# A change to a kernel

A Trainium2 kernel in raw Bass. Each change is traced through the code before it is run; then its result is given, and at the end why.

## The inputs

The reference program's inputs, by name, type and shape:

~~~text
L0_attn_x: float32 [4, 512, 128]
L0_attn_wq: float32 [1024, 128]
L0_attn_bq: float32 [1024]
L0_attn_wk: float32 [1024, 128]
L0_attn_bk: float32 [1024]
L0_attn_wv: float32 [1024, 128]
L0_attn_bv: float32 [1024]
L0_attn_wo: float32 [128, 1024]
L0_attn_bo: float32 [128]
L0_ffn_keys: float32 [16, 128]
L0_ffn_w1: float32 [16, 512, 128]
L0_ffn_b1: float32 [16, 512]
L0_ffn_w2: float32 [16, 128, 512]
L0_ffn_b2: float32 [16, 128]
L0_ffn_rw: float32 [16, 128]
L0_ffn_rb: float32 [16]
L0_c: float32 [4, 128]
L0_wmod: float32 [128, 768]
~~~

## The kernel

This version passes the check below. Parts that the changes do not touch are left out, as marked.

~~~python
import concourse.bass as bass
from concourse import mybir
from contextlib import ExitStack
B, S, E = 4, 512, 128
H, DH = 16, 64
HP = H * DH // 128
TOK = B * S
NT = TOK // 128
QT = S // 128
NX, F, TOPK = 16, 512, 4
FT = F // 128
UNITS = HP * B
WS = 16.0
SCORE_SCALE = DH ** -0.5
EPS = 1e-5
NEG = -1.0e30
FAR = 3.0e38
def adaln_block(nc, x, c_t, wmod, w_qkv, b_qk, bv_rows, wo_t, bo_rows, keys_t, rw_t, rb_row, w1_t, b1_t, w2_t, b2,
                cos_sin, causal, identity, out):
    f32, f16 = mybir.dt.float32, mybir.dt.float16
    ALU = mybir.AluOpType
    ACT = mybir.ActivationFunctionType
    AX = mybir.AxisListType
    ds = bass.ds
    with ExitStack() as ctx:
        def sb(name, shape, dt=f32):
            return ctx.enter_context(nc.sbuf_tensor(name, shape, dt))
        def sem(name):
            return ctx.enter_context(nc.semaphore(name))
        x_tok = sb("x_tok", [128, NT, E])
# ... lines 31 to 33 left out
        xn = big[:, UNITS * S - NT * E:UNITS * S].rearrange("p (t e) -> p t e", t=NT)
        h_f32 = sb("h_f32", [128, TOK])
        h_hi = sb("h_hi", [128, TOK], f16)
        h_lo = sb("h_lo", [128, TOK], f16)
        w_hi = sb("w_hi", [128, 3, 1024], f16)
        w_lo = sb("w_lo", [128, 3, 1024], f16)
        wo_sb = sb("wo_sb", [128, HP, E])
        ident = sb("ident", [128, 128])
# ... lines 42 to 52 left out
        mod_t = sb("mod_t", [128, 4, B])
# ... lines 54 to 56 left out
        stats = sb("stats", [128, NT, 6])
        mv = sb("mv", [128, NT, 2])
        var_e = sb("var_e", [128, NT])
        rstd = sb("rstd", [128, NT])
        half = sb("half", [128, NT])
        raw = [sb(f"raw{m}", [128, S]) for m in range(2)]
        rot_c = [sb(f"rot_c{m}", [128, S]) for m in range(2)]
        rot_s = [sb(f"rot_s{m}", [128, S]) for m in range(2)]
        rot = [sb(f"rot{m}", [128, S]) for m in range(2)]
        ot = sb("ot", [128, HP * S])
        qk = ot[:, :].bitcast(f16).rearrange("p (h m b s) -> p h m b s", h=2, m=2, b=B)
        qk_hi = [[qk[:, 0, m, b, :] for b in range(B)] for m in range(2)]
        qk_lo = [[qk[:, 1, m, b, :] for b in range(B)] for m in range(2)]
        p_sb = [[sb(f"p_sb{s}{a}", [128, S]) for a in range(2)] for s in range(QT)]
        pt_sb = [[sb(f"pt_sb{s}{a}", [128, S]) for a in range(2)] for s in range(2)]
        row_max = [sb(f"row_max{v}", [128, 2 * QT]) for v in range(2)]
        row_sum = [sb(f"row_sum{v}", [128, 2 * QT]) for v in range(2)]
        row_inv = sb("row_inv", [128, QT, 2])
# ... lines 75 to 81 stand in the diff
        k_neg = sb("k_neg", [128, NX])
        ones = sb("ones", [128, 128])
        minus = sb("minus", [128, NX])
        rb_sb = sb("rb_sb", [1, NX])
        logit = sb("logit", [128, NT, NX + 4])
        taken = sb("taken", [128, NT, NX + 4])
        top = sb("top", [128, NT, 8])
        gates = sb("gates", [128, NT, NX])
        gsum = sb("gsum", [128, NT])
        gates_t = sb("gates_t", [NX, TOK])
        b2_sb = sb("b2_sb", [NX, E])
        b1_sb = sb("b1_sb", [128, NX, FT])
        b1_now = [sb(f"b1_now{w}", [128, FT]) for w in range(2)]
        ws_col = sb("ws_col", [128, 1])
        acc = ot[:, 0:NT * E].rearrange("p (t e) -> p t e", t=NT)
        at = [0]
        def carve(cols, dt=f32):
            words = cols if dt == f32 else cols // 2
            ap = big[:, at[0]:at[0] + words]
            at[0] += words
            return ap if dt == f32 else ap.bitcast(dt)
# ... lines 103 to 112 stand in the diff
        ld_x, ld_c, ld_w, ld_k, ld_b = sem("ld_x"), sem("ld_c"), sem("ld_w"), sem("ld_k"), sem("ld_b")
        consts, silu_e, silu_v, mod_mm, mod_ev = sem("consts"), sem("silu_e"), sem("silu_v"), sem("mod_mm"), sem("mod_ev")
        split_hi, split_lo = sem("split_hi"), sem("split_lo")
        dve_own = sem("dve_own")
        ln_var, ln_rstd, ln_xn, ln_tr, ln_f32, ln_hi, ln_lo = (sem(n) for n in (
            "ln_var", "ln_rstd", "ln_xn", "ln_tr", "ln_f32", "ln_hi", "ln_lo"))
        v_mm, v_ev = sem("v_mm"), sem("v_ev")
        proj_mm, raw_done, bias_here, swapped, sin_done, cos_done, rot_sum, qk_hi_done, qk_lo_done = (sem(n) for n in (
            "proj_mm", "raw_done", "bias_here", "swapped", "sin_done", "cos_done", "rot_sum", "qk_hi_done", "qk_lo_done"))
        score_mm, masked, exp_done, pt_mm, pt_a, pt_b, pv_mm, o_ev = (sem(n) for n in (
            "score_mm", "masked", "exp_done", "pt_mm", "pt_a", "pt_b", "pv_mm", "o_ev"))
        ot_mm, wo_mm, wo_ev = sem("ot_mm"), sem("wo_mm"), sem("wo_ev")
        ot_ev = [sem("ot_ev0"), sem("ot_ev1")]
        sq_done, kw_done, logit_mm, logit_ev, shifted, gexp, gates_done, gt_mm, gt_ev, b2_mm, acc_set = (
            sem(n) for n in ("sq_done", "kw_done", "logit_mm", "logit_ev", "shifted", "gexp", "gates_done",
                             "gt_mm", "gt_ev", "b2_mm", "acc_set"))
        wx_ld = [sem("wx_ld0"), sem("wx_ld1")]
        wx_split, wx_own = sem("wx_split"), sem("wx_own")
        up_mm, gelu_done, g_hi_a, g_split, down_mm, weigh, acc_add = (sem(n) for n in (
# ... lines 132 to 138 stand in the diff
            return (hp, g // QT, g % QT) if g >= 0 else (hp - 1, B + g // QT, g % QT)
        LAG = 3
        def ahead(hp, b):
            return (hp, b + 2) if b + 2 < B else (hp + 1, b + 2 - B)
        block = ctx.enter_context(nc.Block())
        @block.sync
        def _(sp):
            sp.dma_start(x_tok[:, :, :], x.rearrange("(t p) e -> p t e", p=128)).then_inc(ld_x, 16)
            sp.dma_start(ident[:, :], identity).then_inc(ld_c, 16)
            sp.dma_start(c_col[:, :], c_t).then_inc(ld_c, 16)
            sp.dma_start(wm[:, :, :], wmod.rearrange("p (m e) -> p m e", m=6)).then_inc(ld_c, 16)
            sp.dma_start(w_raw, w_qkv).then_inc(ld_w, 16)
            sp.dma_start(wo_sb[:, :, :], wo_t.rearrange("p (g e) -> p g e", g=HP)).then_inc(ld_w, 16)
            sp.dma_start(bv_b[:, :], bv_rows).then_inc(ld_b, 16)
            sp.dma_start(rope[:, :, :], cos_sin).then_inc(ld_b, 16)
            sp.dma_start(bqk[:, :, :], b_qk).then_inc(ld_b, 16)
            sp.dma_start(mask[:, :], causal).then_inc(ld_b, 16)
            sp.dma_start(bo_b[:, :], bo_rows).then_inc(ld_b, 16)
            sp.dma_start(k_t[:, :], keys_t).then_inc(ld_k, 16)
            sp.dma_start(rw_sb[:, :], rw_t).then_inc(ld_k, 16)
# ... lines 159 to 166 stand in the diff
                for e in range(2):
                    sp.wait_ge(wx_split, pair * 2 + (e - 1))
                    sp.dma_start(wx_raw[e][:, 0:F], w1_t[ds(pair * 2 + e, 1), :, :].squeeze(0)).then_inc(wx_ld[e], 16)
                    sp.dma_start(wx_raw[e][:, F:2 * F], w2_t[ds(pair * 2 + e, 1), :, :].squeeze(0)).then_inc(wx_ld[e], 16)
            for b in range(B):
                sp.wait_ge(fin, b + 1)
                sp.dma_start(out[b * S:(b + 1) * S, :].rearrange("(t p) e -> p t e", p=128),
                             acc[:, b * QT:(b + 1) * QT, :]).then_inc(stored, 16)
            sp.wait_ge(stored, 16 * B)
        @block.tensor
        def _(pe):
            mm = nc.tensor.matmul
            def three(dst, a_hi, a_lo, b_hi, b_lo, first=True, last=True):
                mm(dst, a_hi, b_hi, start=first, stop=False)
                mm(dst, a_hi, b_lo, start=False, stop=False)
                return mm(dst, a_lo, b_hi, start=False, stop=last)
            pe.wait_ge(ld_c, 48)
            pe.wait_ge(silu_v, 1)
            for n, m in enumerate((0, 1, 3, 4)):
                last = mm(bank[0][:, n * B:(n + 1) * B], wm[:, m, :], silu_c[:, :], start=True, stop=True)
            last.then_inc(mod_mm, 1)
            for n, m in enumerate((2, 5)):
# ... lines 189 to 201 stand in the diff
                for i in range(QT):
                    for part in range(2):
                        k = 2 * i + part
                        if not first:
                            pe.wait_ge(v_ev, b * 8 + (k - 7))
                        rows = ds(b * S + i * 128, 128)
                        cols = slice(part * 512, part * 512 + 512)
                        three(bank[k][:, :], h_hi[:, rows], h_lo[:, rows], w_hi[:, 2, cols], w_lo[:, 2, cols]).then_inc(v_mm, 1)
            pe.wait_ge(gate_ev, 2)
            values_in(0, first=True)
            with pe.Fori(1, B) as b:
                values_in(b)
            def project(hp, b, m):
# ... lines 215 to 217 left out
                toks = slice(b * S, (b + 1) * S)
                cols = ds(hp * 128, 128)
                three(bank[0][:, :], w_hi[:, m, cols], w_lo[:, m, cols], h_hi[:, toks], h_lo[:, toks]).then_inc(proj_mm, 1)
            def scores(hp, b, i):
# ... lines 222 to 229 left out
                for k, (q_part, k_part) in enumerate(parts):
                    for a in range(2):
                        rows = slice(a * 64, a * 64 + 64)
                        last = mm(bank[4 + (i % 2) * 2 + a][:, 0:n], q_part[0][v][rows, i * 128:(i + 1) * 128],
                                  k_part[1][v][rows, 0:n], start=k == 0, stop=k == 2)
                        if k == 2:
                            last.then_inc(score_mm, 1)
            def transposes(hp, b, i):
                u = hp * B + b
                g = u * QT + i
                for a in range(2):
# ... lines 241 to 243 left out
                    for j in range(i + 1):
                        last = nc.tensor.transpose(bank[2 + a][:, j * 128:(j + 1) * 128],
                                                   p_sb[i][a][:, j * 128:(j + 1) * 128], ident[:, :])
                    last.then_inc(pt_mm, 1)
            def values(hp, b, i):
# ... lines 249 to 254 left out
                for a in range(2):
                    for j in range(i + 1):
                        last = mm(bank[1][:, i * 128 + a * 64:i * 128 + a * 64 + 64],
# ... lines 258 to 260 left out
                last.then_inc(pv_mm, 1)
# ... lines 262 to 273 left out
            pe.wait_ge(v_ev, 2 * NT)
# ... lines 275 to 281 left out
            for i in range(QT - LAG, QT):
                transposes(HP - 1, B - 1, i)
                values(HP - 1, B - 1, i - 1)
            values(HP - 1, B - 1, QT - 1)
            pe.wait_ge(o_ev, UNITS)
            def out_transposes(n):
                b, hp = divmod(n, HP)
                if n >= 4:
                    pe.wait_ge(ot_ev[n % 2], (n - 4) // 2 + 1)
                for i in range(QT):
                    last = nc.tensor.transpose(bank[n % 4][:, i * 128:(i + 1) * 128], vo[:, hp, b, i, :], ident[:, :])
                last.then_inc(ot_mm, 1)
            def out_product(n):
                b, hp = divmod(n, HP)
                pe.wait_ge(ot_ev[n % 2], n // 2 + 1)
                if hp == 0 and b >= 2:
                    pe.wait_ge(wo_ev, b - 1)
                for i in range(QT):
                    toks = slice(i * 128, (i + 1) * 128)
# ... lines 301 to 337 stand in the diff
                if tb == 0:
                    pe.wait_ge(wx_split, e + 1)
                for f in range(FT):
                    if not (isinstance(n, int) and n == 0):
                        pe.wait_ge(gelu_done, n * FT + (f + 1 - FT))
                    cols = slice(f * 128, (f + 1) * 128)
                    three(bank[f][:, :], wx_hi[w][:, cols], wx_lo[w][:, cols], h_hi[:, toks], h_lo[:, toks]).then_inc(up_mm, 1)
            def down(e, w, tb):
                n = e * B + tb
                v = tb % 2
                pe.wait_ge(g_split, n * FT + FT)
                pe.wait_ge(g_hi_a, n * 2 + 2)
                if not (isinstance(n, int) and n < 2):
                    pe.wait_ge(weigh, n - 1)
                for i in range(QT):
                    toks = slice(i * 128, (i + 1) * 128)
                    for f in range(FT):
                        cols = slice(F + f * 128, F + (f + 1) * 128)
                        last = three(bank[4 + v][:, toks], g_hi[v][f][:, toks], g_lo[v][f][:, toks],
                                     wx_hi[w][:, cols], wx_lo[w][:, cols], first=f == 0, last=f == FT - 1)
                last.then_inc(down_mm, 1)
# ... lines 359 to 372 stand in the diff
            down(NX - 1, 1, B - 1)
        @block.scalar
        def _(act):
            act.wait_ge(ld_c, 48)
            nc.scalar.activation(c_tmp[:, :], c_col[:, :], ACT.Exp, scale=-1.0).then_inc(silu_e, 1)
# ... lines 378 to 389 stand in the diff
            def fetch_bias(hp):
                nc.scalar.activation(bqk_now[:, :], bqk[:, :, ds(hp, 1)].squeeze(2), ACT.Copy).then_inc(bias_here, 1)
            def unscale(hp, b, m):
                u = hp * B + b
# ... lines 394 to 396 left out
                act.wait_ge(proj_mm, u * 2 + (m + 1))
                nc.scalar.activation(raw[m][:, :], bank[0][:, :], ACT.Identity, bias=bqk_now[:, m:m + 1],
                                     scale=1.0 / WS).then_inc(raw_done, 1)
            def exps(hp, b, i):
                n = (i + 1) * 128
                for a in range(2):
                    k = 2 * i + a
                    act.wait_ge(masked, (hp * B + b) * 8 + (k + 1))
                    nc.scalar.activation(p_sb[i][a][:, 0:n], p_sb[i][a][:, 0:n], ACT.Exp,
                                         bias=row_max[b % 2][:, k:k + 1], scale=-1.0,
                                         accum_out=row_sum[b % 2][:, k:k + 1]).then_inc(exp_done, 1)
            def evacuate(hp, b, i):
                act.wait_ge(pt_mm, ((hp * B + b) * QT + i) * 2 + 1)
                n = (i + 1) * 128
                nc.scalar.activation(pt_sb[i % 2][0][:, 0:n], bank[2][:, 0:n], ACT.Copy).then_inc(pt_a, 1)
            def group(hp, first=False, final=False):
                for b in range(B):
                    for i in range(QT):
                        exps(hp, b, i)
                        if not (first and b == 0 and i < LAG):
# ... lines 417 to 423 left out
                        if i == 1 and not (first and b == 0) and not (final and b == B - 1):
# ... lines 425 to 430 left out
                    qk_round(0, b, m)
            group(0, first=True)
            with act.Fori(1, HP - 1) as hp:
                group(hp)
# ... lines 435 to 455 stand in the diff
                if tb == 0:
                    act.wait_ge(ld_k, 80)
                    nc.scalar.activation(b1_now[w][:, :], b1_sb[:, ds(e, 1), :].squeeze(1), ACT.Copy).then_inc(b1_here, 1)
                    act.wait_ge(b1_here, e + 1)
                for f in range(FT):
# ... lines 461 to 463 left out
                    nc.scalar.activation(g_f32[v][f], bank[f][:, :], ACT.Gelu,
                                         bias=b1_now[w][:, f:f + 1], scale=1.0 / WS).then_inc(gelu_done, 1)
                for f in range(2):
# ... lines 467 to 469 left out
                    nc.scalar.activation(g_hi[v][f], g_f32[v][f], ACT.Copy).then_inc(g_hi_a, 1)
            def expert_pair(pair, last=False):
                for w in range(2):
                    for tb in range(B):
                        hidden(pair * 2 + w, w, tb)
                        if tb == 0 and w == 0 and not (isinstance(pair, int) and pair == 0):
# ... lines 476 to 482 stand in the diff
                expert_pair(pair)
            expert_pair(NX // 2 - 1, last=True)
        @block.vector
        def _(dve):
            own = [0]
            def step(ins):
                own[0] += 1
                ins.then_inc(dve_own, 1)
                dve.wait_ge(dve_own, own[0])
            v = nc.vector
            v.memset(ones[:, :], 1.0).then_inc(consts, 1)
            v.memset(minus[:, :], -1.0).then_inc(consts, 1)
            v.memset(half[:, :], -0.5).then_inc(consts, 1)
            v.memset(ws_col[:, :], WS).then_inc(consts, 1)
            v.memset(logit[:, :, NX:NX + 4], -FAR).then_inc(consts, 1)
            dve.wait_ge(silu_e, 1)
            step(v.tensor_scalar_add(c_tmp[:, :], c_tmp[:, :], 1.0))
# ... lines 500 to 541 stand in the diff
                step(v.tensor_copy(gate[:, :, :], src))
                step(v.tensor_scalar(sign_t[:, :, :], gate[:, :, :], 0.0, 2.0, ALU.is_ge, ALU.mult))
                step(v.scalar_tensor_tensor(gate[:, :, :], gate[:, :, :], -1.0, gate[:, :, :], ALU.mult, ALU.max))
                step(v.tensor_scalar_max(gate[:, :, :], gate[:, :, :], 0.25))
                v.scalar_tensor_tensor(gate[:, :, :], sign_t[:, :, :], -1.0, gate[:, :, :], ALU.add, ALU.mult).then_inc(gate_ev, 1)
            for m in range(3):
                dve.wait_ge(split_hi, m + 1)
                v.scalar_tensor_tensor(w_lo[:, m, :], w_raw[:, m * 1024:(m + 1) * 1024], WS, w_hi[:, m, :],
                                       ALU.mult, ALU.subtract).then_inc(split_lo, 1)
            dve.wait_ge(ld_b, 80)
            dve.wait_ge(split_lo, 3)
            dve.wait_ge(ln_xn, B)
            big_v = big[:, :].rearrange("p (g r) -> p g r", g=HP)
            with dve.Fori(0, B) as b:
                for i in range(QT):
                    for part in range(2):
                        dve.wait_ge(v_mm, b * 8 + (2 * i + part + 1))
                        v.scalar_tensor_tensor(
                            big_v[:, part * 4:part * 4 + 4, ds(b * S + i * 128, 128)],
                            bank[2 * i + part][:, :].rearrange("p (g d) -> p g d", g=4), 1.0 / WS,
                            bv_b[:, part * 512:part * 512 + 512].rearrange("p (g d) -> p g d", g=4),
                            ALU.mult, ALU.add).then_inc(v_ev, 1)
            neighbours = [p ^ 1 for p in range(32)]
            def rotate(hp, b, m):
# ... lines 566 to 570 left out
                v.stream_shuffle(rot_s[m][:, :], raw[m][:, :], neighbours).then_inc(swapped, 1)
                dve.wait_ge(swapped, n + 1)
                v.tensor_tensor(rot_s[m][:, :], rot_s[m][:, :], rope[:, 1, :], ALU.mult).then_inc(sin_done, 1)
# ... lines 574 to 582 left out
            def evacuate(hp, b, i):
                dve.wait_ge(pt_mm, ((hp * B + b) * QT + i) * 2 + 2)
                n = (i + 1) * 128
                v.tensor_copy(pt_sb[i % 2][1][:, 0:n], bank[3][:, 0:n]).then_inc(pt_b, 1)
            def invert(hp, b):
                u = hp * B + b
                dve.wait_ge(exp_done, u * 8 + 8)
                v.reciprocal(row_inv[:, :, :], row_sum[b % 2][:, :].rearrange("p (i a) -> p i a", a=2)).then_inc(o_ev_inv, 1)
            def output(hp, b):
# ... lines 592 to 594 left out
                v.tensor_tensor(big[:, ds(hp * (B * S) + b * S, S)].rearrange("p (i a d) -> p i a d", i=QT, a=2),
                                bank[1][:, :].rearrange("p (i a d) -> p i a d", i=QT, a=2),
                                row_inv[:, :, :].unsqueeze(3).broadcast_to([128, QT, 2, DH]), ALU.mult).then_inc(o_ev, 1)
            def group(hp, first=False, final=False):
                for b in range(B):
                    for i in range(QT):
                        if i == 0 and not (first and b < 2):
                            output(*before(hp, b, 0, 2 * QT)[:2])
                        mask_and_max(hp, b, i)
                        if i == 2 and not (first and b == 0):
# ... lines 605 to 607 left out
                        if not (first and b == 0 and i < LAG):
# ... lines 609 to 612 left out
            group(0, first=True)
            with dve.Fori(1, HP - 1) as hp:
                group(hp)
            group(HP - 1, final=True)
            output(HP - 1, B - 2)
            for i in range(QT - LAG, QT):
# ... lines 619 to 630 stand in the diff
                tiles = x_tok[:, b * QT:(b + 1) * QT, :]
                step(v.scalar_tensor_tensor(mid, bank[4 + b % 2][:, :].rearrange("p (i e) -> p i e", i=QT), 0.0,
# ... lines 633 to 673 stand in the diff
                if not (isinstance(n, int) and n < 2):
                    dve.wait_ge(down_mm, n - 1)
                for f in (2, 3, 0, 1):
                    if f < 2:
# ... lines 678 to 682 left out
                    v.tensor_tensor(g_lo[w][f], g_f32[w][f], g_hi[w][f], ALU.subtract).then_inc(g_split, 1)
            def weigh_output(e, tb):
# ... lines 685 to 688 left out
                v.tensor_tensor(weighted[tb % 2].rearrange("p (i e) -> p i e", i=QT),
                                bank[4 + tb % 2][:, :].rearrange("p (i e) -> p i e", i=QT),
                                gates[:, tb * QT:(tb + 1) * QT, ds(e, 1)].broadcast_to([128, QT, E]),
                                ALU.mult).then_inc(weigh, 1)
# ... lines 693 to 701 stand in the diff
                expert(e)
            weigh_output(NX - 1, B - 1)
            for b in range(B):
                tiles = acc[:, b * QT:(b + 1) * QT, :]
                dve.wait_ge(acc_add, B * (NX - 1) + b + 1)
                step(v.tensor_tensor(tiles, tiles, gate_b[:, b, :].unsqueeze(1).broadcast_to([128, QT, E]), ALU.mult))
                v.tensor_tensor(tiles, tiles, x_tok[:, b * QT:(b + 1) * QT, :], ALU.add).then_inc(fin, 1)
# ... lines 709 to 718 stand in the diff
                    pool.wait_ge(rot_sum, n - 1)
                pool.wait_ge(raw_done, n + 1)
                g.tensor_tensor(rot_c[m][:, :], raw[m][:, :], rope[:, 0, :], ALU.mult).then_inc(cos_done, 1)
                pool.wait_ge(cos_done, n + 1)
                pool.wait_ge(sin_done, n + 1)
                if not (isinstance(n, int) and n < 2):
                    pool.wait_ge(qk_lo_done, n - 1)
# ... lines 726 to 732 stand in the diff
                    rotated(0, b, m)
            with pool.Fori(1, HP) as hp:
# ... lines 735 to 741 stand in the diff
                    pool.wait_ge(wx_split, e)
                pool.wait_ge(wx_ld[w], (e - w) * 16 + 32)
                g.tensor_tensor(wx_f32, wx_raw[w], ws_col[:, 0:1].broadcast_to([128, 2 * F]), ALU.mult).then_inc(wx_own, 1)
                pool.wait_ge(wx_own, e + 1)
                pool.wait_ge(wx_hi_done, e + 1)
                g.tensor_tensor(wx_lo[w], wx_f32, wx_hi[w], ALU.subtract).then_inc(wx_split, 1)
            def gather(e, tb):
                n = e * B + tb
                pool.wait_ge(weigh, n + 1)
# ... lines 751 to 759 stand in the diff
                    split_weights(pair * 2 + w, w)
                    for tb in range(B):
                        gather(pair * 2 + w - 1, tb)
            for tb in range(B):
                gather(NX - 1, tb)
# ... lines 765 to 809 left out
~~~

## The check

Each version is built for the chip and then run in the instruction-level simulator with its race detector on. The run must end, and the outputs must be finite and agree with the reference within bounds. A version can fail by a data race, a semaphore race, a deadlock, NaN or inf, wrong values, a read of memory that it has not written, or a refusal by the build. The simulator fills memory that was never written with NaN and refuses most reads of bytes that still belong to an earlier tile.

## Change 1, to the kernel above

~~~diff
--- before.py
+++ after.py
@@ -75,7 +75,7 @@
         waited = sb("waited", [128, QT + 2])
         ot_t = [pt_sb[n // 2][n % 2] for n in range(4)]
         o_mid = [sb(f"o_mid{v}", [128, S]) for v in range(2)]
-        h_sq = rot_c[0]
+        h_sq = rot_c + rot_s
         k_t = sb("k_t", [128, NX])
         k_w = sb("k_w", [128, NX])
         rw_sb = sb("rw_sb", [128, NX])
@@ -103,10 +103,10 @@
         g_f32 = [[carve(S) for _ in range(FT)] for _ in range(2)]
         g_hi = [[carve(S, f16) for _ in range(FT)] for _ in range(2)]
         g_lo = [[carve(S, f16) for _ in range(FT)] for _ in range(2)]
-        wx_raw = [carve(2 * F) for _ in range(2)]
-        wx_f32 = carve(2 * F)
-        wx_hi = [carve(2 * F, f16) for _ in range(2)]
-        wx_lo = [carve(2 * F, f16) for _ in range(2)]
+        wx_raw = [w_hi[:, 0:2, :].rearrange("p m e -> p (m e)").bitcast(f32), carve(2 * F)]
+        wx_f32 = w_lo[:, 0:2, :].rearrange("p m e -> p (m e)").bitcast(f32)
+        wx_hi = [w_hi[:, 2, :], carve(2 * F, f16)]
+        wx_lo = [w_lo[:, 2, :], carve(2 * F, f16)]
         weighted = [carve(S) for _ in range(2)]
         assert at[0] <= UNITS * S - NT * E
         bank = [ctx.enter_context(nc.psum_tensor(f"bank{n}", [128, 512], f32)) for n in range(8)]
@@ -132,7 +132,7 @@
             "up_mm", "gelu_done", "g_hi_a", "g_split", "down_mm", "weigh", "acc_add"))
         wx_hi_done, b1_here = sem("wx_hi_done"), sem("b1_here")
         o_ev_inv, kw_own, g_hi_v = sem("o_ev_inv"), sem("kw_own"), sem("g_hi_v")
-        gate_ev = sem("gate_ev")
+        gate_ev, b2_ws = sem("gate_ev"), sem("b2_ws")
         fin, stored = sem("fin"), sem("stored")
         def before(hp, b, i, back):
             g = (b * QT + i) - back
@@ -159,8 +159,11 @@
             sp.dma_start(rb_sb[:, :], rb_row).then_inc(ld_k, 16)
             sp.dma_start(b2_sb[:, :], b2).then_inc(ld_k, 16)
             sp.dma_start(b1_sb[:, :, :], b1_t).then_inc(ld_k, 16)
-            sp.wait_ge(ot_mm, B * HP)
             for e in range(2):
+                if e == 0:
+                    sp.wait_ge(proj_mm, 2 * UNITS)
+                else:
+                    sp.wait_ge(ot_mm, B * HP)
                 sp.dma_start(wx_raw[e][:, 0:F], w1_t[e, :, :]).then_inc(wx_ld[e], 16)
                 sp.dma_start(wx_raw[e][:, F:2 * F], w2_t[e, :, :]).then_inc(wx_ld[e], 16)
             with sp.Fori(1, NX // 2) as pair:
@@ -189,13 +192,16 @@
                 for b in range(B):
                     last = mm(bank[1 + n][:, b * E:(b + 1) * E], silu_b[:, b, :], wm[:, m, :], start=True, stop=True)
                 last.then_inc(mod_mm, 1)
-            def ln_transposes(ln):
-                for b in range(B):
-                    pe.wait_ge(ln_xn, ln * B + b + 1)
-                    for i in range(QT):
-                        last = nc.tensor.transpose(bank[4 + b][:, i * 128:(i + 1) * 128], xn[:, b * QT + i, :], ident[:, :])
-                    last.then_inc(ln_tr, 1)
-            ln_transposes(0)
+            def ln_transposes(ln, b):
+                pe.wait_ge(ln_xn, ln * B + b + 1)
+                if ln == 1 and b:
+                    pe.wait_ge(ln_f32, B + b)
+                for i in range(QT):
+                    last = nc.tensor.transpose(bank[6 if ln else 4 + b][:, i * 128:(i + 1) * 128],
+                                               xn[:, b * QT + i, :], ident[:, :])
+                last.then_inc(ln_tr, 1)
+            for b in range(B):
+                ln_transposes(0, b)
             pe.wait_ge(ln_lo, B)
             pe.wait_ge(split_lo, 3)
             def values_in(b, first=False):
@@ -301,37 +307,49 @@
                     last = mm(bank[4 + b % 2][:, toks], ot_t[n % 4][:, toks], wo_sb[:, hp, :],
                               start=hp == 0 and i == 0, stop=hp == HP - 1, skip_group_check=True)
                 last.then_inc(wo_mm, 1)
-            for n in range(B * HP):
-                out_transposes(n)
-                if n >= 2:
-                    out_product(n - 2)
+            def logits(b):
+                pe.wait_ge(kw_done, 1)
+                pe.wait_ge(ln_f32, B + b + 1)
+                pe.wait_ge(sq_done, b + 1)
+                for t in range(b * QT, (b + 1) * QT):
+                    dst = bank[7][:, t * NX:(t + 1) * NX]
+                    own = slice((t % QT) * 128, (t % QT + 1) * 128)
+                    mm(dst, h_f32[:, t * 128:(t + 1) * 128], k_w[:, :], start=True, stop=False)
+                    mm(dst, h_sq[b][:, own], minus[:, :], start=False, stop=False)
+                    mm(dst, ones[:, :], k_neg[:, :], start=False, stop=False)
+                    last = mm(dst, ones[0:1, :], rb_sb[0:1, :], start=False, stop=True)
+                last.then_inc(logit_mm, 1)
+            def gate_transposes(b):
+                pe.wait_ge(gates_done, b + 1)
+                if b:
+                    pe.wait_ge(gt_ev, b)
+                for i in range(QT):
+                    last = nc.tensor.transpose(bank[6][0:NX, i * 128:(i + 1) * 128], gates[:, b * QT + i, :], ident[:, :])
+                last.then_inc(gt_mm, 1)
+            def output_bias(b):
+                pe.wait_ge(gt_ev, b + 1)
+                if b:
+                    pe.wait_ge(acc_set, b)
+                else:
+                    pe.wait_ge(b2_ws, 1)
+                    pe.wait_ge(shifted, B)
+                for i in range(QT):
+                    t = b * QT + i
+                    last = mm(bank[7][:, i * 128:(i + 1) * 128], gates_t[:, t * 128:(t + 1) * 128], b2_sb[:, :],
+                              start=True, stop=True)
+                last.then_inc(b2_mm, 1)
+            for k in range(B):
+                for j in range(HP):
+                    out_transposes(k * HP + j)
+                    if k or j >= 2:
+                        out_product(k * HP + j - 2)
+                    if j == 0 and k >= 2:
+                        logits(k - 2)
+                    if j == 5 and k:
+                        ln_transposes(1, k - 1)
             out_product(B * HP - 2)
             out_product(B * HP - 1)
-            pe.wait_ge(wo_ev, B)
-            ln_transposes(1)
-            pe.wait_ge(kw_done, 1)
-            for t in range(NT):
-                if t % QT == 0:
-                    pe.wait_ge(ln_f32, B + t // QT + 1)
-                    pe.wait_ge(sq_done, t // QT + 1)
-                dst = bank[0][:, t * NX:(t + 1) * NX]
-                mm(dst, h_f32[:, t * 128:(t + 1) * 128], k_w[:, :], start=True, stop=False)
-                mm(dst, (rot_c + rot_s)[t // QT][:, (t % QT) * 128:(t % QT + 1) * 128], minus[:, :], start=False, stop=False)
-                mm(dst, ones[:, :], k_neg[:, :], start=False, stop=False)
-                last = mm(dst, ones[0:1, :], rb_sb[0:1, :], start=False, stop=True)
-            last.then_inc(logit_mm, 1)
-            pe.wait_ge(gates_done, 1)
-            for b in range(B):
-                for i in range(QT):
-                    last = nc.tensor.transpose(bank[1 + b][0:NX, i * 128:(i + 1) * 128], gates[:, b * QT + i, :], ident[:, :])
-                last.then_inc(gt_mm, 1)
-            for b in range(B):
-                pe.wait_ge(gt_ev, b + 1)
-                for i in range(QT):
-                    t = b * QT + i
-                    last = mm(bank[1 + b][:, i * 128:(i + 1) * 128], gates_t[:, t * 128:(t + 1) * 128], b2_sb[:, :],
-                              start=True, stop=True)
-                last.then_inc(b2_mm, 1)
+            logits(B - 2)
             def up(e, w, tb):
                 n = e * B + tb
                 toks = slice(tb * S, (tb + 1) * S)
@@ -359,14 +377,25 @@
             def expert_pair(pair, first=False):
                 for w in range(2):
                     for tb in range(B):
+                        if first and w == 0:
+                            pe.wait_ge(ln_lo, B + tb + 1)
                         up(pair * 2 + w, w, tb)
-                        if not (first and w == 0 and tb == 0):
+                        if first and w == 0:
+                            if tb == 0:
+                                ln_transposes(1, B - 1)
+                                logits(B - 1)
+                            else:
+                                gate_transposes(tb - 1)
+                                down(0, 0, tb - 1)
+                                output_bias(tb - 1)
+                            if tb == B - 1:
+                                gate_transposes(tb)
+                                output_bias(tb)
+                        elif not (first and w == 0 and tb == 0):
                             if tb:
                                 down(pair * 2 + w, w, tb - 1)
                             else:
                                 down(pair * 2 + w - 1, 1 - w, B - 1)
-            pe.wait_ge(acc_set, B)
-            pe.wait_ge(ln_lo, 2 * B)
             expert_pair(0, first=True)
             with pe.Fori(1, NX // 2) as pair:
                 expert_pair(pair)
@@ -378,12 +407,12 @@
             act.wait_ge(ld_w, 32)
             for m in range(3):
                 nc.scalar.activation(w_hi[:, m, :], w_raw[:, m * 1024:(m + 1) * 1024], ACT.Copy, scale=WS).then_inc(split_hi, 1)
-            def ln_split(ln):
-                for b in range(B):
-                    act.wait_ge(ln_f32, ln * B + b + 1)
-                    toks = slice(b * S, (b + 1) * S)
-                    nc.scalar.activation(h_hi[:, toks], h_f32[:, toks], ACT.Copy).then_inc(ln_hi, 1)
-            ln_split(0)
+            def ln_round(ln, b):
+                act.wait_ge(ln_f32, ln * B + b + 1)
+                toks = slice(b * S, (b + 1) * S)
+                nc.scalar.activation(h_hi[:, toks], h_f32[:, toks], ACT.Copy).then_inc(ln_hi, 1)
+            for b in range(B):
+                ln_round(0, b)
             def qk_round(hp, b, m):
                 act.wait_ge(rot_sum, (hp * B + b) * 2 + (m + 1))
                 nc.scalar.activation(qk_hi[m][b], rot[m][:, :], ACT.Copy).then_inc(qk_hi_done, 1)
@@ -435,21 +464,31 @@
             group(HP - 1, final=True)
             for i in range(QT - LAG, QT):
                 evacuate(HP - 1, B - 1, i)
-            for n in range(0, B * HP, 2):
-                act.wait_ge(ot_mm, n + 1)
-                if n >= 4:
-                    act.wait_ge(wo_mm, n - 3)
-                nc.scalar.activation(ot_t[n % 4][:, :], bank[n % 4][:, :], ACT.Copy).then_inc(ot_ev[0], 1)
-            ln_split(1)
-            for b in range(B):
-                nc.scalar.activation((rot_c + rot_s)[b][:, :], h_f32[:, b * S:(b + 1) * S], ACT.Square).then_inc(sq_done, 1)
-            act.wait_ge(shifted, 1)
-            nc.scalar.activation(gates[:, :, :], gates[:, :, :], ACT.Exp).then_inc(gexp, 1)
             def round_weights(e, w):
                 act.wait_ge(wx_ld[w], (e - w) * 16 + 32)
                 if not (isinstance(e, int) and e < 2):
                     act.wait_ge(down_mm, e * B - B)
                 nc.scalar.activation(wx_hi[w], wx_raw[w], ACT.Copy, scale=WS).then_inc(wx_hi_done, 1)
+            def gate_exp(b):
+                act.wait_ge(shifted, b + 1)
+                tiles = gates[:, b * QT:(b + 1) * QT, :]
+                nc.scalar.activation(tiles, tiles, ACT.Exp).then_inc(gexp, 1)
+            round_weights(0, 0)
+            for k in range(B + 1):
+                for j in range(0, HP, 2):
+                    n = k * HP + j
+                    if k < B:
+                        act.wait_ge(ot_mm, n + 1)
+                        if n >= 4:
+                            act.wait_ge(wo_mm, n - 3)
+                        nc.scalar.activation(ot_t[n % 4][:, :], bank[n % 4][:, :], ACT.Copy).then_inc(ot_ev[0], 1)
+                    if j == 4 and k >= 2:
+                        gate_exp(k - 2)
+                    if j == 6 and k:
+                        act.wait_ge(ln_f32, B + k)
+                        nc.scalar.activation(h_sq[k - 1][:, :], h_f32[:, (k - 1) * S:k * S], ACT.Square).then_inc(sq_done, 1)
+                        ln_round(1, k - 1)
+            gate_exp(B - 1)
             def hidden(e, w, tb):
                 n = e * B + tb
                 v = tb % 2
@@ -476,7 +515,6 @@
                             round_weights(pair * 2 + 1, 1)
                         if tb == 0 and w == 1 and not last:
                             round_weights(pair * 2 + 2, 0)
-            round_weights(0, 0)
             round_weights(1, 1)
             expert_pair(0)
             with act.Fori(1, NX // 2 - 1) as pair:
@@ -500,42 +538,46 @@
             step(v.reciprocal(c_tmp[:, :], c_tmp[:, :]))
             step(v.tensor_tensor(silu_c[:, :], c_col[:, :], c_tmp[:, :], ALU.mult))
             v.tensor_copy(silu_b[:, :, :], silu_c[:, :].unsqueeze(2).broadcast_to([128, B, 128])).then_inc(silu_v, 1)
-            def ln_normalise(ln):
-                with dve.Fori(0, NT) as t:
-                    v.bn_stats(stats[:, ds(t, 1), :].squeeze(1), x_tok[:, ds(t, 1), :].squeeze(1)).then_inc(dve_own, 1)
-                own[0] += NT
+            def ln_statistics(ln, b):
+                tiles = range(b * QT, (b + 1) * QT)
+                for t in tiles:
+                    v.bn_stats(stats[:, t, :], x_tok[:, t, :]).then_inc(dve_own, 1)
+                own[0] += QT
                 dve.wait_ge(dve_own, own[0])
-                for t in range(NT):
+                for t in tiles:
                     v.bn_aggr(mv[:, t, :], stats[:, t, :]).then_inc(dve_own, 1)
-                own[0] += NT
+                own[0] += QT
                 dve.wait_ge(dve_own, own[0])
-                v.tensor_scalar_add(var_e[:, :], mv[:, :, 1], EPS).then_inc(ln_var, 1)
-                dve.wait_ge(ln_rstd, ln + 1)
-                for b in range(B):
-                    for i in range(QT):
-                        t = b * QT + i
-                        last = v.tensor_scalar(xn[:, t, :], x_tok[:, t, :], mv[:, t, 0:1], rstd[:, t:t + 1],
-                                               ALU.subtract, ALU.mult)
-                    last.then_inc(ln_xn, 1)
-            def ln_modulate(ln):
-                for b in range(B):
-                    dve.wait_ge(ln_tr, ln * B + b + 1)
-                    toks = slice(b * S, (b + 1) * S)
-                    v.tensor_scalar(h_f32[:, toks], bank[4 + b][:, :], mod_t[:, 2 * ln + 1, b:b + 1],
-                                    mod_t[:, 2 * ln, b:b + 1], ALU.mult, ALU.add).then_inc(ln_f32, 1)
-                for b in range(B):
-                    dve.wait_ge(ln_hi, ln * B + b + 1)
-                    toks = slice(b * S, (b + 1) * S)
-                    v.tensor_tensor(h_lo[:, toks], h_f32[:, toks], h_hi[:, toks], ALU.subtract).then_inc(ln_lo, 1)
+                v.tensor_scalar_add(var_e[:, b * QT:(b + 1) * QT], mv[:, b * QT:(b + 1) * QT, 1], EPS).then_inc(ln_var, 1)
+            def ln_normalise(ln, b):
+                dve.wait_ge(ln_rstd, ln * B + b + 1)
+                for t in range(b * QT, (b + 1) * QT):
+                    last = v.tensor_scalar(xn[:, t, :], x_tok[:, t, :], mv[:, t, 0:1], rstd[:, t:t + 1],
+                                           ALU.subtract, ALU.mult)
+                last.then_inc(ln_xn, 1)
+            def ln_modulate(ln, b):
+                dve.wait_ge(ln_tr, ln * B + b + 1)
+                v.tensor_scalar(h_f32[:, b * S:(b + 1) * S], bank[6 if ln else 4 + b][:, :], mod_t[:, 2 * ln + 1, b:b + 1],
+                                mod_t[:, 2 * ln, b:b + 1], ALU.mult, ALU.add).then_inc(ln_f32, 1)
+            def ln_low(ln, b):
+                dve.wait_ge(ln_hi, ln * B + b + 1)
+                toks = slice(b * S, (b + 1) * S)
+                v.tensor_tensor(h_lo[:, toks], h_f32[:, toks], h_hi[:, toks], ALU.subtract).then_inc(ln_lo, 1)
             dve.wait_ge(ld_x, 16)
-            ln_normalise(0)
+            for b in range(B):
+                ln_statistics(0, b)
+            for b in range(B):
+                ln_normalise(0, b)
             dve.wait_ge(mod_mm, 1)
             v.tensor_copy(mod_t[:, :, :], bank[0][:, 0:4 * B].rearrange("p (m b) -> p m b", m=4)).then_inc(mod_ev, 1)
             dve.wait_ge(mod_ev, 1)
             v.tensor_scalar_add(mod_t[:, 1, :], mod_t[:, 1, :], 1.0).then_inc(mod_ev, 1)
             v.tensor_scalar_add(mod_t[:, 3, :], mod_t[:, 3, :], 1.0).then_inc(mod_ev, 1)
             dve.wait_ge(mod_ev, 3)
-            ln_modulate(0)
+            for b in range(B):
+                ln_modulate(0, b)
+            for b in range(B):
+                ln_low(0, b)
             for n, gate in enumerate((gate_a, gate_b)):
                 dve.wait_ge(mod_mm, n + 2)
                 src = bank[1 + n][:, :].rearrange("p (b e) -> p b e", b=B)
@@ -619,12 +661,10 @@
                 evacuate(HP - 1, B - 1, i)
             invert(HP - 1, B - 1)
             output(HP - 1, B - 1)
-            for b in range(B):
-                for n in range(b * HP + 1, (b + 1) * HP, 2):
-                    dve.wait_ge(ot_mm, n + 1)
-                    if n >= 4:
-                        dve.wait_ge(wo_mm, n - 3)
-                    v.tensor_copy(ot_t[n % 4][:, :], bank[n % 4][:, :]).then_inc(ot_ev[1], 1)
+            v.scalar_tensor_tensor(k_w[:, :], k_t[:, :], 2.0, rw_sb[:, :], ALU.mult, ALU.add).then_inc(kw_own, 1)
+            v.scalar_tensor_tensor(k_neg[:, :], k_t[:, :], -1.0, k_t[:, :], ALU.mult, ALU.mult).then_inc(kw_done, 1)
+            v.tensor_scalar(b2_sb[:, :], b2_sb[:, :], WS, None, ALU.mult).then_inc(b2_ws, 1)
+            def add_attention(b):
                 dve.wait_ge(wo_mm, (b + 1) * HP)
                 mid = o_mid[b % 2][:, :].rearrange("p (i e) -> p i e", i=QT)
                 every = [128, QT, E]
@@ -633,41 +673,65 @@
                                             bo_b[:, :].unsqueeze(1).broadcast_to(every), ALU.add, ALU.add))
                 step(v.tensor_tensor(mid, mid, gate_a[:, b, :].unsqueeze(1).broadcast_to(every), ALU.mult))
                 v.tensor_tensor(tiles, tiles, mid, ALU.add).then_inc(wo_ev, 1)
-            dve.wait_ge(wo_ev, B)
-            ln_normalise(1)
-            dve.wait_ge(ld_k, 80)
-            v.scalar_tensor_tensor(k_w[:, :], k_t[:, :], 2.0, rw_sb[:, :], ALU.mult, ALU.add).then_inc(kw_own, 1)
-            v.scalar_tensor_tensor(k_neg[:, :], k_t[:, :], -1.0, k_t[:, :], ALU.mult, ALU.mult).then_inc(kw_done, 1)
-            ln_modulate(1)
-            dve.wait_ge(logit_mm, 1)
-            step(v.tensor_copy(logit[:, :, 0:NX], bank[0][:, 0:NT * NX].rearrange("p (t x) -> p t x", t=NT)))
-            for t in range(NT):
-                v.max(top[:, t, :], logit[:, t, 0:NX]).then_inc(dve_own, 1)
-            own[0] += NT
-            dve.wait_ge(dve_own, own[0])
-            v.tensor_tensor(gates[:, :, :], logit[:, :, 0:NX], top[:, :, 0:1].broadcast_to([128, NT, NX]),
-                            ALU.subtract).then_inc(shifted, 1)
-            step(v.memset(top[:, :, TOPK:8], -FAR))
-            for t in range(NT):
-                v.match_replace(taken[:, t, :], top[:, t, :], logit[:, t, :], FAR).then_inc(dve_own, 1)
-            own[0] += NT
-            dve.wait_ge(dve_own, own[0])
-            step(v.tensor_single_scalar(taken[:, :, 0:NX], taken[:, :, 0:NX], FAR, ALU.is_equal))
-            dve.wait_ge(gexp, 1)
-            step(v.tensor_tensor(gates[:, :, :], gates[:, :, :], taken[:, :, 0:NX], ALU.mult))
-            step(v.reduce_sum(gsum[:, :], gates[:, :, :], AX.X))
-            step(v.reciprocal(gsum[:, :], gsum[:, :]))
-            v.tensor_tensor(gates[:, :, :], gates[:, :, :], gsum[:, :].unsqueeze(2).broadcast_to([128, NT, NX]),
-                            ALU.mult).then_inc(gates_done, 1)
-            for b in range(B):
+                dve.wait_ge(wo_ev, b + 1)
+            def choose(b):
+                tiles = slice(b * QT, (b + 1) * QT)
+                each = range(b * QT, (b + 1) * QT)
+                dve.wait_ge(logit_mm, b + 1)
+                step(v.tensor_copy(logit[:, tiles, 0:NX],
+                                   bank[7][:, b * QT * NX:(b + 1) * QT * NX].rearrange("p (t x) -> p t x", t=QT)))
+                for t in each:
+                    v.max(top[:, t, :], logit[:, t, 0:NX]).then_inc(dve_own, 1)
+                own[0] += QT
+                dve.wait_ge(dve_own, own[0])
+                v.tensor_tensor(gates[:, tiles, :], logit[:, tiles, 0:NX], top[:, tiles, 0:1].broadcast_to([128, QT, NX]),
+                                ALU.subtract).then_inc(shifted, 1)
+                dve.wait_ge(shifted, b + 1)
+                step(v.memset(top[:, tiles, TOPK:8], -FAR))
+                for t in each:
+                    v.match_replace(taken[:, t, :], top[:, t, :], logit[:, t, :], FAR).then_inc(dve_own, 1)
+                own[0] += QT
+                dve.wait_ge(dve_own, own[0])
+                step(v.tensor_single_scalar(taken[:, tiles, 0:NX], taken[:, tiles, 0:NX], FAR, ALU.is_equal))
+            def weights_of(b):
+                tiles = slice(b * QT, (b + 1) * QT)
+                part, total = gates[:, tiles, :], gsum[:, tiles]
+                dve.wait_ge(gexp, b + 1)
+                step(v.tensor_tensor(part, part, taken[:, tiles, 0:NX], ALU.mult))
+                step(v.reduce_sum(total, part, AX.X))
+                step(v.reciprocal(total, total))
+                v.scalar_tensor_tensor(part, part, 1.0 / WS, total.unsqueeze(2).broadcast_to([128, QT, NX]),
+                                       ALU.mult, ALU.mult).then_inc(gates_done, 1)
+            for k in range(B + 1):
+                for j in range(1, HP, 2):
+                    n = k * HP + j
+                    if k < B:
+                        dve.wait_ge(ot_mm, n + 1)
+                        if n >= 4:
+                            dve.wait_ge(wo_mm, n - 3)
+                        v.tensor_copy(ot_t[n % 4][:, :], bank[n % 4][:, :]).then_inc(ot_ev[1], 1)
+                    if j == 1 and k:
+                        add_attention(k - 1)
+                        ln_statistics(1, k - 1)
+                    if j == 3 and k:
+                        ln_normalise(1, k - 1)
+                    if j == 3 and k >= 2:
+                        choose(k - 2)
+                    if j == 5 and k:
+                        ln_modulate(1, k - 1)
+                    if j == 5 and k >= 2:
+                        weights_of(k - 2)
+                    if j == 7 and k:
+                        ln_low(1, k - 1)
+            choose(B - 1)
+            weights_of(B - 1)
+            def evacuate_gates(b):
                 dve.wait_ge(gt_mm, b + 1)
-                v.tensor_copy(gates_t[:, b * S:(b + 1) * S], bank[1 + b][0:NX, :]).then_inc(gt_ev, 1)
-            for b in range(B):
+                v.tensor_copy(gates_t[:, b * S:(b + 1) * S], bank[6][0:NX, :]).then_inc(gt_ev, 1)
+            def start_sum(b):
                 dve.wait_ge(b2_mm, b + 1)
                 v.tensor_copy(acc[:, b * QT:(b + 1) * QT, :],
-                              bank[1 + b][:, :].rearrange("p (i e) -> p i e", i=QT)).then_inc(acc_set, 1)
-            dve.wait_ge(gt_mm, B)
-            step(v.tensor_scalar(gates[:, :, :], gates[:, :, :], 1.0 / WS, None, ALU.mult))
+                              bank[7][:, :].rearrange("p (i e) -> p i e", i=QT)).then_inc(acc_set, 1)
             def hidden_split(e, tb):
                 n = e * B + tb
                 w = tb % 2
@@ -693,9 +757,16 @@
             def expert(e, first=False):
                 for tb in range(B):
                     hidden_split(e, tb)
+                    if first and tb:
+                        evacuate_gates(tb - 1)
                     if tb:
                         weigh_output(e, tb - 1)
-                    elif not first:
+                    if first and tb:
+                        start_sum(tb - 1)
+                    if first and tb == B - 1:
+                        evacuate_gates(tb)
+                        start_sum(tb)
+                    if not (tb or first):
                         weigh_output(e - 1, B - 1)
             expert(0, first=True)
             with dve.Fori(1, NX) as e:
@@ -709,10 +780,11 @@
         @block.gpsimd
         def _(pool):
             g = nc.gpsimd
-            def rsqrt(ln):
+            def rsqrt(ln, b):
+                tiles = slice(b * QT, (b + 1) * QT)
                 pool.wait_ge(consts, 5)
-                pool.wait_ge(ln_var, ln + 1)
-                g.tensor_tensor(rstd[:, :], var_e[:, :], half[:, :], ALU.pow).then_inc(ln_rstd, 1)
+                pool.wait_ge(ln_var, ln * B + b + 1)
+                g.tensor_tensor(rstd[:, tiles], var_e[:, tiles], half[:, tiles], ALU.pow).then_inc(ln_rstd, 1)
             def rotated(hp, b, m):
                 n = (hp * B + b) * 2 + m
                 if not (isinstance(n, int) and n < 2):
@@ -726,7 +798,8 @@
                 g.tensor_tensor(rot[m][:, :], rot_c[m][:, :], rot_s[m][:, :], ALU.add).then_inc(rot_sum, 1)
                 pool.wait_ge(qk_hi_done, n + 1)
                 g.tensor_tensor(qk_lo[m][b], rot[m][:, :], qk_hi[m][b], ALU.subtract).then_inc(qk_lo_done, 1)
-            rsqrt(0)
+            for b in range(B):
+                rsqrt(0, b)
             pool.wait_ge(ld_b, 80)
             for b in range(B):
                 for m in range(2):
@@ -735,7 +808,6 @@
                 for b in range(B):
                     for m in range(2):
                         rotated(hp, b, m)
-            rsqrt(1)
             def split_weights(e, w):
                 pool.wait_ge(consts, 5)
                 if not (isinstance(e, int) and e == 0):
@@ -751,9 +823,11 @@
                 part = acc[:, tb * QT:(tb + 1) * QT, :]
                 g.tensor_tensor(part, part, weighted[tb % 2].rearrange("p (i e) -> p i e", i=QT), ALU.add).then_inc(acc_add, 1)
             split_weights(0, 0)
+            for b in range(B):
+                rsqrt(1, b)
             split_weights(1, 1)
-            pool.wait_ge(acc_set, B)
             for tb in range(B):
+                pool.wait_ge(acc_set, tb + 1)
                 gather(0, tb)
             with pool.Fori(1, NX // 2) as pair:
                 for w in range(2):
~~~

### Trace

1. The hunks, in order:
- `h_sq` becomes the list `rot_c + rot_s`.
- `wx_raw[0]`, `wx_f32`, `wx_hi[0]` and `wx_lo[0]` move into `w_hi` and `w_lo`.
- The semaphore `b2_ws` is new.
- SP waits `proj_mm` for e=0 and `ot_mm` for e=1.
- PE splits the second norm by batch into bank 6. Logits and output bias use bank 7, gate transposes bank 6, interleaved with the output product and the first expert.
- ACT issues `round_weights(0, 0)` early and takes squares, rounding and exps per batch.
- DVE splits statistics, normalise, modulate, top-k and weights by batch. The `k_w`, `k_neg` and `b2_sb` work moves ahead of the loop. 1/WS moves into the gates.
- Pool takes `rsqrt` per batch and waits `acc_set` per batch.

2. Does the weight alias fit and come late enough? `w_hi[:, 0:2, :]` is 2048 f16, which is 1024 f32 = 2*F. `w_hi[:, 2, :]` is 1024 f16 = 2*F. The e=0 DMA waits `proj_mm` at 2*UNITS = 64, the last projection. The `values_in` reads of part 2 come earlier on PE, where the Trainium skill says matmuls complete in program order. ACT writes `wx_hi[0]` after `wx_ld[0]` at 32, and Pool writes `wx_f32` after the same wait. The shapes and order hold. `wx_raw[1]` lies in `big` and still waits `ot_mm` at 32.

3. Does `xn` overwrite live `vo`? `xn` covers columns 14336 to 16383 of `big`, which is unit hp=7. Batch b's part is unit (7, b), read by `out_transposes(b*8+7)`. `ln_normalise(1, b)` follows `dve.wait_ge(wo_mm, (b + 1) * HP)`, and product b*8+7 depends on that transpose. For b=0: `wo_mm` 8 means transpose 7 is complete. Closed.

4. Can the interleaving deadlock? At k=1, DVE copies n=9, then waits `wo_mm` 8. PE issues `out_product(7)` at j=1, right after transpose 9, and its `ot_ev[1]` 4 comes from n=7, already copied. `ln_normalise(1, 0)` at j=3 needs `ln_rstd` 5. Pool reaches `rsqrt(1, 0)` after `split_weights(0, 0)`, which needs `wx_hi_done` 1, and ACT issues that before its loop. PE's `ln_transposes(1, 0)` at j=5 then gets `ln_xn` 5. At k=2, j=0, `logits(0)` needs `ln_f32` 5 and `sq_done` 1, both from k=1. Product 16 needs `wo_ev` 1, also from k=1. No cycle here.

5. The tail: DVE at k=4 runs `add_attention(3)`, `choose(2)` on `logits(2)`, then waits `ln_tr` 8. PE reaches `ln_transposes(1, 3)` after `up(0, 0, 0)`, which needs only `ln_lo` 5 and `wx_split` 1. ACT's `gate_exp(2)` needs `shifted` 3, its last square needs `ln_f32` 8, and `gate_exp(3)` needs `shifted` 4 after `logits(3)`. Only then does `hidden(0, 0, 0)` free banks 0 to 3 for PE's `up(0, 0, 1)`. In the first expert, `down(0, 0, 2)` waits `weigh` 1, produced at DVE's tb=1. All of these advance.

6. Is bank 7 rewritten under a read? `choose(0)` reads it at k=2, j=3. `logits(1)` comes at k=3, j=0, after PE has waited `ot_ev[1]` for a copy at n=21, issued behind that read on DVE. `logits(3)` waits `ln_f32` 8, which follows the `choose(2)` read. `output_bias(0)` waits `shifted` 4, behind the copy of `choose(3)`, and later ones wait `acc_set`. For bank 6, the second-norm transposes wait `ln_f32`; `gate_transposes(0)` waits `gates_done`, and by then the preceding `logits(3)` has waited `ln_f32` 8. Both banks are ordered.

7. Values: `b2_sb` is scaled by WS and the gates by 1/WS, so the `b2` term is unscaled. The expert term keeps the earlier 1/WS. `weights_of` multiplies exp times mask by 1/WS and by the reciprocal sum. The arithmetic agrees.

8. Who orders the inputs of the moved setup work? The new DVE lines, right after `output(HP - 1, B - 1)`, are:
`v.scalar_tensor_tensor(k_w[:, :], k_t[:, :], 2.0, rw_sb[:, :], ...)`,
`v.scalar_tensor_tensor(k_neg[:, :], k_t[:, :], -1.0, k_t[:, :], ...)`,
`v.tensor_scalar(b2_sb[:, :], b2_sb[:, :], WS, ...)`.
The writers are SP DMAs that increment `ld_k` by 16 each: `k_t`, `rw_sb`, `rb_sb`, `b2_sb`, `b1_sb`, 80 in all. The removed block held `dve.wait_ge(ld_k, 80)` directly before the `k_w` line. No added line waits on `ld_k`.

9. Could another wait carry it? DVE's `dve.wait_ge(ld_b, 80)` covers five other DMAs. PE's `logits` waits `kw_done`, `ln_f32` and `sq_done`, none of which descends from `ld_k`, yet it reads `rb_sb`. The printed waiter on `ld_k` is ACT's in `hidden` at `tb == 0`, after `gate_exp(B - 1)`, far later. SP itself never waits on it. `wx_ld[0]` is a later DMA from the same issuer, and the Trainium skill's DMA page says DMAs through one queue are not ordered in completion; only the full semaphore count shows landed data. ACT and Pool wait for `wx_ld[0]` only after the attention, so on DVE here it says nothing about `k_t`. Some DVE lines in the attention helpers are left out; the visible structure gives them no reason to wait on `ld_k`, and the passing code placed that wait at this first use.

10. The consequence: the DMA writes of `k_t`, `rw_sb` and `b2_sb` against the DVE reads, and the in-place write of `b2_sb` against its load, have no ordering edge. In time the loads would have landed long before, so values would probably be right, but the race detector judges edges rather than times.

11. Forecast: the alias, the interleaving, the banks and the scaling hold in the places traced. The fault met first is the missing `ld_k` wait before the `k_w` instruction, present on every schedule, and reported as a data race between a load and a vector read.

Verdict before the run: it fails with a data race (chance of passing: 5 in 100).

### Result

The version failed with a data race.

~~~text
RaceCondition: Single-core race (core 0)
READ(k_t) without proper synchronization with prior op WRITE(k_t) that updates ld_k to 16, but this READ only waited on ld_k >= 0. The prior op is SDMA packets on HWDGE queue of SP (qSPDynamicHW) engines 0,1,2,3,4,5,6,7,8,9,10,11,12,13,14,15 (#11 on engine 0).
Prior Instruction I-63 :  SP DMACopy out=[dt.float32@k_t_set:[[16, 128], [1, 16]]] in=[dt.float32@in_keys_t_set:[[16, 128], [1, 16]]] queue=qSPDynamicHW mode=Copy oob_is_err=True cce_op=AluOpType.bypass single_packet=False ant_dge_precooked=True  update:S[ld_k]+=16
Current Instruction I-5982 : DVE TensorScalarPtr out=[dt.float32@k_w_set:[[16, 128], [1, 16]]] in=[dt.float32@k_t_set:[[16, 128], [1, 16]], 2, dt.float32@rw_sb_set:[[16, 128], [1, 16]]] op0=AluOpType.mult reverse0=False op1=AluOpType.add reverse1=False apply_transpose=False is_tensor_scalar_addr=False is_scalar_tensor_tensor=True is_tensor_tensor_scan=False negate_second_output=False  update:S[kw_own]++1
~~~

## Trying a fix

Step 8 of the trace found this fault. The message's prior op I-63 loads `k_t` and takes `ld_k` to 16; I-5982 is the moved DVE `k_w` instruction, ordered after only `ld_k >= 0`. The wait for 80 belongs directly before it.

~~~diff
--- before.py
+++ after.py
@@ -662,4 +662,5 @@
             invert(HP - 1, B - 1)
             output(HP - 1, B - 1)
+            dve.wait_ge(ld_k, 80)
             v.scalar_tensor_tensor(k_w[:, :], k_t[:, :], 2.0, rw_sb[:, :], ALU.mult, ALU.add).then_inc(kw_own, 1)
             v.scalar_tensor_tensor(k_neg[:, :], k_t[:, :], -1.0, k_t[:, :], ALU.mult, ALU.mult).then_inc(kw_done, 1)
~~~

Five loads of 16 make 80, so the wait covers `k_t`, `rw_sb` and `b2_sb` on DVE. PE's `rb_sb` read follows through `kw_done`. SP issues these loads ahead of its first wait, so no deadlock arises. The remaining risk is a second race that the first one hid, in the aliased weight buffers or the interleaved banks; the printed waits there appear to close, which makes a pass likely. Chance of passing: 85 in 100.

The patched version passed the check.

The run confirms that the one wait closes the race on `k_t`, and that the check finds no race on the other loads of the group and no second fault behind it; it was not run on a chip. The patch cures the fault, at the place where DVE first uses these loads. It gives up no part of the change: the moved work stays ahead of the loop. DVE also waits for `b1_sb`, which it does not read there, because `ld_k` counts all five loads together. The printed code shows no other place to mend.

## Why change 1 failed

The rule comes from the message and from the Trainium skill's page on DMA: only the full completion count shows that data has landed. Before the change, `dve.wait_ge(ld_k, 80)` directly before the `k_w` line gave DVE that proof, and PE's read of `rb_sb` took it over through `kw_done`.

On a chip the missing order is real, since a late load would give stale keys or let the `b2_sb` load overwrite the scaled values. The loads are issued at the start and read after all attention, so they have likely landed long before; harm is unlikely but nothing guarantees it (not run).

The trace in hindsight. The forecast was right. Steps 8 and 9 decided it: the removed wait, the five loads, and no other wait that descends from `ld_k`. One detail of step 1, which the opening of step 8 repeats, does not fit the diff: the `b2_sb` scaling is not moved work, since no removed line holds it; the change adds it. This does not alter the forecast. The patched version differs from the failing one by the single wait, so for the simulator it also settles the doubts about the weight alias, the interleaving, banks 6 and 7 and the WS scaling. The `rw_sb` and `b2_sb` hazards of steps 8 and 10 are further cases of the same omission; the message does not name them, and the same wait closes them. Step 9 left some DVE helper lines unseen; the message's count for DVE confirms that they hold no such wait.

To carry over. When setup instructions move out of a block that is rewritten, or are added beside it, list every wait the old block held. For each DMA-loaded operand at the new place, find a wait on that load's semaphore at its full count, either earlier on the reading engine or on another engine whose later signal the reader waits for, as PE does for `rb_sb` through `kw_done`.
